# A change to a kernel

A Trainium2 kernel in raw Bass. Each change is traced through the code before it is run; then its result is given, and at the end why.

## The inputs

The reference program's inputs, by name, type and shape:

~~~text
x: float32 [4, 256, 256]
fside_BxSxS_0: float32 [4, 256, 256]
cond_512: float32 [4, 64]
L0_cond_w: float32 [256]
L0_cond_u: float32 [256]
L0_ffn_weight1: bfloat16 [704, 256]
L0_ffn_weight2: bfloat16 [704, 256]
L0_ffn_weight3: bfloat16 [256, 704]
L1_cond_w: float32 [256]
L1_cond_u: float32 [256]
L1_ffn_router_w: float32 [256, 8]
L1_ffn_gate_w: float32 [8, 256, 256]
L1_ffn_up_w: float32 [8, 256, 256]
L1_ffn_down_w: float32 [8, 256, 256]
L1_ffn_shared_gate_w: float32 [256, 256]
L1_ffn_shared_up_w: float32 [256, 256]
L1_ffn_shared_down_w: float32 [256, 256]
L2_cond_w: float32 [256]
L2_cond_u: float32 [256]
L2_ffn_w_gate: float32 [1024, 256]
L2_ffn_w_up: float32 [1024, 256]
L2_ffn_w_down: float32 [256, 1024]
L2_ffn_ln_weight: float32 [1024]
L3_cond_w: float32 [256]
L3_cond_u: float32 [256]
L3_ffn_ln1_w: float32 [256]
L3_ffn_ln2_w: float32 [256]
L3_ffn_wq: float32 [256, 2048]
L3_ffn_wk: float32 [256, 2048]
L3_ffn_wv: float32 [256, 2048]
L3_ffn_wo: float32 [2048, 256]
L3_ffn_gate_w: float32 [16, 256]
L3_ffn_eg_w: float32 [16, 176, 256]
L3_ffn_eu_w: float32 [16, 176, 256]
L3_ffn_ed_w: float32 [16, 256, 176]
L3_ffn_sg_w: float32 [352, 256]
L3_ffn_su_w: float32 [352, 256]
L3_ffn_sd_w: float32 [256, 352]
~~~

## The kernel

This version passes the check below. Parts that the changes do not touch are left out, as marked.

~~~python
from contextlib import ExitStack
import concourse.bass as bass
from concourse import mybir
F32 = mybir.dt.float32
F32R = mybir.dt.float32r
BF16 = mybir.dt.bfloat16
ALU = mybir.AluOpType
ACT = mybir.ActivationFunctionType
AX = mybir.AxisListType
P = 128
BATCH, SEQ, D = 4, 256, 256
T = BATCH * SEQ
KD = D // P
W = 512
NCH = KD * T // W
LAYERS = 4
ROUND = 12582912.0
# ... lines 18 to 31 left out
class Kit:
    def __init__(self, nc):
        self.nc, self.numbers = nc, []
# ... lines 35 to 42 left out
    k.X = sb("X", [P, KD, T], F32)
    k.XC = sb("XC", [P, KD, T], F32)
    k.ONES = sb("ONES", [P, P], F32)
    k.IDB = sb("IDB", [P, P], BF16)
    k.IDF = sb("IDF", [P, P], F32)
# ... lines 48 to 100 left out
class GainVector:
    def __init__(self, v, k, c):
        self.v, self.k, self.c, self.slot = v, k, c, gain_slot(c)
        self.layer, self.j = gain_layer(c)
        self.at = 2 * c
# ... lines 106 to 124 left out
    def add(self):
# ... lines 126 to 150 left out
def cond_scalar(act, k, s, XH=None):
    for n, j in enumerate(ORDER):
        if s.res is not None:
            act.wait_ge(s.res, n + 1)
        if n >= 2:
            act.wait_ge(s.xc, n - 1)
        act.activation(s.SG[:, n % 2], chunk(k.X[:], j), ACT.Sigmoid).then_inc(s.sig, 1)
# ... lines 158 to 161 left out
def cond_high(act, k, s, XH, n):
    act.wait_ge(s.xc, n + 1)
    act.activation(chunk(XH[:], ORDER[n]), chunk(k.XC[:], ORDER[n]), ACT.Copy).then_inc(s.xh, 1)
def cond_vector(v, k, s, par, acc=None, XH=None, XL=None):
    def residual(n):
        j = ORDER[n]
        v.tensor_tensor(chunk(k.X[:], j), chunk(k.X[:], j), acc[j][:], ALU.add).then_inc(s.res, 1)
    def low(n):
        v.wait_ge(s.xh, n + 1)
        v.tensor_tensor(chunk(XL[:], ORDER[n]), chunk(k.XC[:], ORDER[n]), chunk(XH[:], ORDER[n]).bitcast(F32),
                        ALU.subtract).then_inc(s.xl, 1)
    if acc is not None:
        residual(0)
        residual(1)
    for n, j in enumerate(ORDER):
        if acc is not None and n + 2 < NCH:
            residual(n + 2)
        v.wait_ge(s.sig, n + 1)
        v.tensor_tensor(chunk(k.XC[:], j), s.SG[:, n % 2], chunk(k.GAIN[:, par], j), ALU.mult).then_inc(s.xc, 1)
        if XL is not None and n >= 1:
            low(n - 1)
# ... lines 183 to 190 stand in the diff
        self.xh = sem(f"xh_{name}")
        self.xl = sem(f"xl_{name}")
def layer0(nc, k, io):
    b12, b3 = COLS12 // BLOCK, COLS3 // BLOCK
    NPAIR = 2 * len(F0_TILES)
    NSTEP = len(NF4_FROM)
    RING = 3
    nb12, nb3 = -(-COLS12 // W), -(-COLS3 // W)
    with ExitStack() as ctx:
        def sb(name, shape, dt):
            return ctx.enter_context(nc.sbuf_tensor(name, shape, dt))
        def sem(name):
            return k.numbered(name)
        banks = k.banks
        half_banks = [b[:].bitcast(BF16) for b in banks]
# ... lines 206 to 235 left out
        XH = sb("XH0", [P, KD, T], F32R)
        XL = sb("XL0", [P, KD, T], F32R)
        S = sb("S0", [P, 2, W], F32)
        H = sb("H0", [P, 2, W], F32)
        scal_d = nc.dram_tensor("block_max", (3 * NB,), BF16).ap()
        deq_d = nc.dram_tensor("block_scale", (3 * NB,), BF16).ap()
        cond = Cond("l0", sb, sem, residual=False)
        with nc.sbuf_tensor("STEP", [P, RING, COLS12], BF16) as STEP:
# ... lines 244 to 343 left out
        def _(v):
# ... lines 345 to 347 left out
            v.tensor_reduce(bm[:, 0:b12], blocks(W12, BLOCK), AX.X, ALU.max,
                            apply_absolute_value=True).then_inc(bmax, 1)
            v.tensor_reduce(bm[:, b12:], blocks(W3, BLOCK), AX.X, ALU.max,
                            apply_absolute_value=True).then_inc(bmax, 1)
# ... lines 352 to 467 left out
        def _(pe):
# ... lines 469 to 507 left out
            def up(q):
# ... lines 509 to 512 left out
                pe.wait_ge(cond.xl, 2 * (n + 1))
                if q >= 2:
                    pe.wait_ge(hmul, q - 1)
                for o in range(2):
                    for i, (h, part) in enumerate([(0, XH), (0, XL), (1, XH), (1, XL)]):
                        mm = pe.matmul(banks[2 * (q % 2) + o][:], WT12[:, h, o * FF0 + f0:o * FF0 + f0 + P],
                                       part[:, h, n * W:(n + 1) * W], start=(i == 0), stop=(i == 3))
                mm.then_inc(gate_up, 1)
            def down(q):
# ... lines 522 to 525 left out
                for m in range(KD):
                    for part in (HH, HL):
                        mm = pe.matmul(acc[2 * m + n][:], WT3[0:size, f, m * P:(m + 1) * P], part[0:size, q % 4],
                                       start=(f == 0 and part is HH), stop=(f == len(F0_TILES) - 1 and part is HL))
                mm.then_inc(down0, 1)
            for q in range(NPAIR + 2):
                if q < NPAIR:
                    up(q)
# ... lines 534 to 539 stand in the diff
UP1, DOWN1 = KD * F1, 2 * KD * F1
TILES1 = (T + E1 * (P - 1)) // P
RING1 = 3
FIRST_GAIN1 = 2 * NCH
def gain_pieces():
    for c in range(FIRST_GAIN1, LAYERS * NCH):
        for what in ("den", "num", "add", "divide"):
            yield c, what
PIECES1 = list(gain_pieces())
STEPS1 = 4
# ... lines 550 to 555 stand in the diff
        def sb(name, shape, dt):
            return ctx.enter_context(nc.sbuf_tensor(name, shape, dt))
        def sem(name):
            return k.numbered(name)
        banks = k.banks
        acc = [banks[4 + j] for j in range(NCH)]
# ... lines 562 to 586 left out
        XTOK = sb("XTOK1", [P, NT, D], F32)
        XIN = sb("XIN1", [P, RING1, D], F32)
        XT = sb("XT1", [P, 2, KD * P], F32)
        SS = sb("SS1", [P, 2, W], F32)
        HS = sb("HS1", [P, 4, W], F32)
        ST = sb("ST1", [P, 2, F1], F32)
# ... lines 593 to 606 stand in the diff
        lg = banks[6][:, 0:NT * E1].rearrange("p (t e) -> p t e", e=E1)
        rank = banks[7][:, 0:NT * E1].rearrange("p (t e) -> p t e", e=E1)
        total = banks[7][:, NT * E1:(NT + 1) * E1]
        shared_banks = [(banks[4], banks[5]), (banks[0], banks[1])]
# ... lines 611 to 614 left out
        block = ctx.enter_context(nc.Block())
        @block.sync
        def _(sp):
            sp.dma_start(RW[:], io["l1_router"]).then_inc(r_in, 16)
# ... lines 619 to 624 stand in the diff
            def load(j):
                if j >= RING1:
                    sp.wait_ge(xt_turned, j - RING1 + 1)
                sp.dma_start(XIN[:, j % RING1], xs_d[j * P:(j + 1) * P]).then_inc(x_in[j % RING1], 16)
            sp.wait_ge(scat, 16 * NT)
            for j in range(RING1):
                load(j)
            for j in range(TILES1):
                if j + RING1 < TILES1:
# ... lines 634 to 639 stand in the diff
            for e in range(E1):
                pool.memset(PRIO[:, e:e + 1], float(E1 - e)).then_inc(consts, 1)
            pool.memset(ONE8[:], 1.0).then_inc(consts, 1)
            pool.memset(ALL[:], 1.0).then_inc(consts, 1)
            pool.memset(BEFORE[:], 1.0).then_inc(made, 1)
            pool.wait_ge(made, 2)
# ... lines 646 to 653 left out
            for t in range(NT):
                pool.wait_ge(xtok, t + 1)
                pool.indirect_dma_start(xs_d, bass.IndirectOffsetOnAxis(ap=SLOT[:, t:t + 1], axis=0), XTOK[:, t],
                                        None).then_inc(scat, 16)
            for c in range(FIRST_GAIN1 + 2, LAYERS * NCH):
# ... lines 659 to 664 stand in the diff
        @block.scalar
        def _(act):
            cond_scalar(act, k, cond)
# ... lines 668 to 671 left out
            for t in range(NT):
                act.activation(XTOK[:, t], banks[t // 2][:, (t % 2) * D:(t % 2 + 1) * D], ACT.Copy,
                               scale=score[:, t:t + 1]).then_inc(xtok, 1)
            for q in range(4):
# ... lines 676 to 678 left out
                act.activation(SS[:, q % 2], shared_banks[q % 2][0][:], ACT.Silu).then_inc(s_silu, 1)
            def turn(j):
# ... lines 681 to 683 left out
                act.activation(XT[:, j % 2], banks[2][:, 0:KD * P], ACT.Copy).then_inc(xt, 1)
            def product(j):
                act.wait_ge(h_turned, j + 1)
                if j >= 2:
                    act.wait_ge(down, j - 1)
                act.activation(HF[:, j % 2], banks[3][:, 0:F1], ACT.Copy).then_inc(hf, 1)
            def result(j):
                act.wait_ge(down, j + 1)
                if j >= RING1:
                    act.wait_ge(y_out[j % RING1], 16 * (j // RING1))
                act.activation(YO[:, j % RING1], banks[4 + j % 2][:, 0:D], ACT.Copy).then_inc(y, 1)
            turn(0)
            for j in range(TILES1):
                if j + 1 < TILES1:
                    turn(j + 1)
                act.wait_ge(up, j + 1)
                if j >= 2:
                    act.wait_ge(h, j - 1)
                act.activation(ST[:, j % 2], banks[j % 2][:, 0:F1], ACT.Silu).then_inc(silu, 1)
                if j >= 1:
# ... lines 704 to 709 stand in the diff
        @block.vector
        def _(v):
            cond_vector(v, k, cond, 1, acc)
            v.wait_ge(logits, 1)
            v.tensor_reduce(top[:], lg, AX.X, ALU.max).then_inc(rt, 1)
# ... lines 715 to 720 left out
            v.tensor_reduce(kmax[:], KEY[:], AX.X, ALU.max).then_inc(rt, 1)
# ... lines 722 to 724 left out
            v.tensor_scalar(need[:], total, 63.5, 1.0 / P, ALU.add, ALU.mult).then_inc(pos, 1)
            v.wait_ge(pos, 1)
            v.tensor_scalar(tiles[:], need[:], ROUND, ROUND, ALU.add, ALU.subtract).then_inc(pos, 1)
            v.wait_ge(pos, 2)
            v.tensor_tensor_scan(ends[:], ONE8[:], tiles[:], 0.0, ALU.mult, ALU.add).then_inc(pos, 1)
            v.wait_ge(pos, 3)
            v.tensor_tensor(begin[:], ends[:], tiles[:], ALU.subtract).then_inc(pos, 1)
# ... lines 732 to 734 left out
            v.scalar_tensor_tensor(AT[:], over_tokens(begin[:]), float(P), rank, ALU.mult, ALU.add).then_inc(pos, 1)
            v.wait_ge(pos, 5)
            v.tensor_reduce(which[:], PAST[:], AX.X, ALU.add).then_inc(pos, 1)
# ... lines 738 to 740 left out
            v.tensor_reduce(place[:], AT[:], AX.X, ALU.add).then_inc(pos, 1)
# ... lines 742 to 744 left out
            def piece(c, what):
# ... lines 746 to 748 left out
                elif what == "num":
                    g.num_scans()
                elif what == "add":
                    g.add()
                else:
                    g.divide()
            for q in range(STEPS1):
                v.wait_ge(s_silu, q + 1)
                v.tensor_tensor(HS[:, q], SS[:, q % 2], shared_banks[q % 2][1][:], ALU.mult).then_inc(s_h, 1)
                piece(*PIECES1[q])
            for j in range(TILES1):
                v.wait_ge(silu, j + 1)
                if j >= 2:
                    v.wait_ge(h_turned, j - 1)
# ... lines 763 to 768 stand in the diff
            pe.wait_ge(r_in, 16)
            for t in range(NT):
                for i in range(KD):
                    mm = pe.matmul(lg[:, t], k.XC[:, i, t * P:(t + 1) * P], RW[:, i], start=(i == 0), stop=(i == KD - 1))
            mm.then_inc(logits, 1)
            for t in range(NT):
                for i in range(KD):
                    mm = pe.transpose(banks[t // 2][:, (t % 2) * D + i * P:(t % 2) * D + (i + 1) * P],
                                      k.XC[:, i, t * P:(t + 1) * P], k.IDF[:])
# ... lines 778 to 802 left out
            def turn(j):
# ... lines 804 to 830 left out
            def tile_down(j, at):
# ... lines 832 to 838 left out
                mm.then_inc(down, 1)
# ... lines 840 to 842 left out
            turn(0)
            for j in range(TILES1):
                if j + 1 < TILES1:
                    turn(j + 1)
                at[j] = pe.value_load(EID[0:1, j:j + 1], min_val=0, max_val=(E1 - 1) * WCOLS1)
                tile_up(j, at[j])
                if j >= 1:
# ... lines 850 to 855 stand in the diff
            for m in range(KD):
                for n in range(2):
                    if m == 0:
                        pe.wait_ge(y, TILES1 - (TILES1 - 1 - n) % 2)
                    else:
                        pe.wait_ge(k.g_done, LAYERS * NCH)
# ... lines 862 to 865 left out
            for t in range(NT):
                pe.wait_ge(y_in[t], 16)
                for m in range(KD):
# ... lines 869 to 876 stand in the diff
        def sb(name, shape, dt):
            return ctx.enter_context(nc.sbuf_tensor(name, shape, dt))
        def sem(name):
# ... lines 880 to 894 stand in the diff
        KG = sb("KG2", [P, NT], F32)
        KU = sb("KU2", [P, NT], F32)
        S = sb("S2", [P, 2, W], F32)
        H = sb("H2", [P, NT, FF2], F32)
# ... lines 899 to 905 stand in the diff
        m2r = sb("m2r2", [P, NT], F32)
        s2 = sb("s2_2", [P, NT], F32)
        i2 = sb("i2_2", [P, NT], F32)
# ... lines 909 to 1113 stand in the diff
EPS3 = 1e-6
class Norm:
    def __init__(self, name, sb, sem, XH, XL, HN, col):
        self.XH, self.XL, self.HN, self.col = XH, XL, HN, col
        self.SQ = sb(f"SQ_{name}", [P, KD, T], F32)
        self.ms = sb(f"ms_{name}", [P, T // P], F32)
        self.rt = sb(f"rt_{name}", [P, T // P], F32)
        self.rstd = sb(f"rstd_{name}", [P, T // P], F32)
        self.sq, self.sums, self.mean, self.root, self.rec, self.spread, self.xn, self.xh, self.xl = [
            sem(f"{n}_{name}") for n in "sq sums mean root rec spread xn xh xl".split()]
    def squares(self, act, k):
        for h in range(KD):
            act.activation(self.SQ[:, h], k.XC[:, h], ACT.Square).then_inc(self.sq, 1)
    def scalar(self, act, k):
        act.wait_ge(self.mean, 1)
        act.activation(self.rt[:], self.ms[:], ACT.Sqrt).then_inc(self.root, 1)
        for n in range(NCH):
            act.wait_ge(self.xn, n + 1)
            j = ORDER[n]
            act.activation(chunk(self.XH[:], j), chunk(self.HN[:], j), ACT.Copy).then_inc(self.xh, 1)
    def vector(self, v, k, LN):
        v.wait_ge(self.sums, 1)
        v.tensor_scalar(self.ms[:], k.banks[0][:, 0:T // P], 1.0 / D, EPS3, ALU.mult, ALU.add).then_inc(self.mean, 1)
        v.wait_ge(self.root, 1)
        v.reciprocal(self.rstd[:], self.rt[:]).then_inc(self.rec, 1)
# ... lines 1139 to 1181 left out
def layer3_cond(nc, k):
    with ExitStack() as ctx:
        cond = Cond("l3", lambda n, s, d: ctx.enter_context(nc.sbuf_tensor(n, s, d)),
                    lambda n: ctx.enter_context(nc.semaphore(n)), residual=True)
# ... lines 1186 to 1193 left out
def layer3_attention(nc, k, io):
    scale = float(HD) ** -0.5
    with ExitStack() as ctx:
        def sb(name, shape, dt):
            return ctx.enter_context(nc.sbuf_tensor(name, shape, dt))
        def sem(name):
            return ctx.enter_context(nc.semaphore(name))
        banks = k.banks
        XH = sb("XH3", [P, KD, T], F32R)
        XL = sb("XL3", [P, KD, T], F32R)
        HN = sb("HN3", [P, KD, T], F32)
        LN = sb("LN3", [P, 2, KD], F32)
        RAW = sb("RAW3", [P, 2, 4 * GCOL], F32)
# ... lines 1207 to 1215 left out
        mx = sb("mx3", [P, 2, 2], F32)
# ... lines 1217 to 1222 left out
        raw_in = [sem("raw_in0_3"), sem("raw_in1_3")]
# ... lines 1224 to 1275 left out
        def _(act):
# ... lines 1277 to 1283 left out
            def body(g, u, r):
                for kind, n, at in steps_of(g):
# ... lines 1286 to 1290 left out
                    if kind == "S":
                        q = 8 * g + n
                        act.wait_ge(negmax, q + 1)
                        for i, (a, b) in enumerate(((0, P), (P, 3 * P))):
                            act.activation(EX[:, s, a:b], EX[:, s, a:b], ACT.Exp, bias=nm[:, s, i:i + 1],
                                           scale=scale, accum_out=rs[:, s, i:i + 1]).then_inc(expd, 1)
# ... lines 1297 to 1313 left out
        def _(v):
# ... lines 1315 to 1320 left out
            def body(g, u, r):
                for kind, n, to in steps_of(g):
# ... lines 1323 to 1327 left out
                    if kind == "S":
# ... lines 1329 to 1331 left out
                        for i, (a, b) in enumerate(((0, P), (P, 3 * P))):
                            v.tensor_tensor_reduce(EX[:, s, a:b], banks[2 + s][:, a:b], MASK[:, 2 * P - (b - a):],
                                                   1.0, NEG, ALU.add, ALU.max,
                                                   accum_out=mx[:, s, i:i + 1]).then_inc(rowmax, 1)
# ... lines 1336 to 1358 left out
        def _(pe):
            norm.tensor(pe, k)
            def project(g, slot, n):
# ... lines 1362 to 1378 left out
                else:
                    head, c2 = (0, n) if n < 4 else (1, n - 8)
                    half = c2 % 2
# ... lines 1382 to 1387 left out
            def output(slot, n, heads):
                m, half = n // 2, n % 2
# ... lines 1390 to 1456 left out
    at, end = c * P, min((c + 1) * P, TAILS3)
# ... lines 1458 to 1468 left out
class Packed:
    TWS = 3
    def __init__(self, nc, k, sb, sem, weights, routed_d, XH, XL):
        self.k, self.weights, self.routed_d, self.X = k, weights, routed_d, (XH, XL)
        self.RAW = sb("RAW_l4", [P, 2, 3 * GC3], F32)
        self.WH = sb("WH_l4", [P, 2, 3 * GC3], F32R)
        self.WL = sb("WL_l4", [P, 2, 3 * GC3], F32R)
        self.TW = sb("TW_l4", [P, self.TWS, T], F32)
        self.S = sb("S_l4", [P, 2, W], F32)
        self.B = sb("B_l4", [P, 2, W], F32)
        self.H = sb("H_l4", [P, 2, W], F32)
        self.HH = sb("HH_l4", [P, 4, W], F32R)
        self.HL = sb("HL_l4", [P, 4, W], F32R)
        self.raw_in = [sem(f"raw_in{n}_l4") for n in range(2)]
        self.tw_in = [sem(f"tw_in{n}_l4") for n in range(self.TWS)]
        self.raw_count, self.tw_count = {}, {}
        self.tw_one, self.w_high, self.w_low, self.gate_up, self.silu, self.upped, self.hidden, self.h_high, \
            self.h_low, self.down = [sem(n + "_l4") for n in
                                     "tw_one w_high w_low gate_up silu upped hidden h_high h_low down".split()]
        raw, tw = [0, 0], [0] * self.TWS
        for i in range(UNITS3):
            n = 2 if i < PAIRS3 else 2 * sum(len(list(pieces(2 * (i - PAIRS3) + f))) for f in range(len(chunks_of(i))))
            raw[i % 2] += 16 * n
            self.raw_count[i] = raw[i % 2]
        for w in range(1, SETS3):
            tw[w % self.TWS] += 16 * (2 if w < PAIRS3 else len(list(pieces(w - PAIRS3))))
            self.tw_count[w] = tw[w % self.TWS]
# ... lines 1496 to 1523 left out
        for at, n, pair, which in parts:
# ... lines 1525 to 1582 left out
    def vector(self, v):
        def product(q):
            rows = STEPS3[q][3]
            v.wait_ge(self.silu, q + 1)
            v.wait_ge(self.upped, q + 1)
            if q >= 2:
                v.wait_ge(self.h_high, q - 1)
                v.wait_ge(self.h_low, q - 1)
            v.tensor_tensor(self.H[0:rows, q % 2], self.S[0:rows, q % 2], self.B[0:rows, q % 2],
                            ALU.mult).then_inc(self.hidden, 1)
# ... lines 1593 to 1637 left out
def layer3_experts(nc, k, io):
    NT = T // P
    with ExitStack() as ctx:
        def sb(name, shape, dt):
            return ctx.enter_context(nc.sbuf_tensor(name, shape, dt))
        def sem(name):
            return ctx.enter_context(nc.semaphore(name))
        banks = k.banks
        XH = sb("XH4", [P, KD, T], F32R)
        XL = sb("XL4", [P, KD, T], F32R)
        HN = sb("HN4", [P, KD, T], F32)
# ... lines 1649 to 1658 left out
        routed_d = nc.dram_tensor("routed4", (EXPERTS3 + 1, T), F32).ap()
        norm = Norm("l3b", sb, sem, XH, XL, HN, 1)
        ex = Packed(nc, k, sb, sem, io["l3_experts"], routed_d, XH, XL)
        r_in, ln_in, logits, rt, ex_, turned, rows, sent = [
# ... lines 1663 to 1749 left out
def store(nc, k, io):
    with ExitStack() as ctx:
        added = ctx.enter_context(nc.semaphore("added"))
        owned = ctx.enter_context(nc.semaphore("owned"))
        sent = ctx.enter_context(nc.semaphore("sent"))
        block = ctx.enter_context(nc.Block())
        @block.vector
        def _(v):
            for n, j in enumerate(ORDER):
                v.tensor_tensor(chunk(k.XC[:], j), chunk(k.XC[:], j), k.banks[4 + j][:], ALU.add).then_inc(owned, 1)
                v.wait_ge(owned, n + 1)
                v.tensor_tensor(chunk(k.X[:], j), chunk(k.X[:], j), chunk(k.XC[:], j), ALU.add).then_inc(added, 1)
        @block.sync
        def _(sp):
            for n, j in enumerate(ORDER):
                sp.wait_ge(added, n + 1)
                sp.dma_start(io["out"][:, j * W:(j + 1) * W], chunk(k.X[:], j)).then_inc(sent, 16)
            sp.wait_ge(sent, 16 * NCH)
def build(nc, io):
    with ExitStack() as kept:
        k = Kit(nc)
        make_kept(nc, k, lambda name, shape, dt: kept.enter_context(nc.sbuf_tensor(name, shape, dt)))
        k.banks = [kept.enter_context(nc.psum_tensor(f"bank{i}", [P, W], F32)) for i in range(8)]
        with ExitStack() as ctx:
# ... lines 1774 to 1779 stand in the diff
        layer3_attention(nc, k, io)
        layer3_experts(nc, k, io)
        store(nc, k, io)
def kernel(**inputs):
# ... lines 1784 to 1787 left out
    def features(x):
        x = x.reshape(-1, x.shape[-1]).T
        return x.reshape(-1, P, x.shape[-1]).transpose(1, 0, 2)
    def rows(x):
        return x.reshape(-1, P, x.shape[-1]).transpose(1, 0, 2)
# ... lines 1793 to 1835 left out
    io = {name: nc.dram_tensor(name, x.shape, mybir.dt.from_np(x.dtype), kind="ExternalInput").ap()
          for name, x in host.items()}
    io["out"] = nc.dram_tensor("out", (P, KD * T), F32, kind="ExternalOutput").ap()
# ... lines 1839 to 1842 left out
~~~

## The check

Each version is built for the chip and then run in the instruction-level simulator with its race detector on. The run must end, and the outputs must be finite and agree with the reference within bounds. A version can fail by a data race, a semaphore race, a deadlock, NaN or inf, wrong values, a read of memory that it has not written, or a refusal by the build. The simulator fills memory that was never written with NaN and refuses most reads of bytes that still belong to an earlier tile.

## Change 1, to the kernel above

~~~diff
--- before.py
+++ after.py
@@ -183,8 +183,8 @@
     if XL is not None:
         low(NCH - 1)
 class Cond:
-    def __init__(self, name, sb, sem, residual):
-        self.SG = sb(f"SG_{name}", [P, 2, W], F32)
+    def __init__(self, name, sb, sem, residual, SG=None):
+        self.SG = sb(f"SG_{name}", [P, 2, W], F32) if SG is None else SG
         self.res = sem(f"res_{name}") if residual else None
         self.sig = sem(f"sig_{name}")
         self.xc = sem(f"xc_{name}")
@@ -534,6 +534,8 @@
                 if q >= 2:
                     down(q - 2)
 LAG = 2
+FF2 = 1024
+CHUNKS2 = FF2 // P
 E1 = 8
 F1 = 256
 WCOLS1 = 3 * KD * F1
@@ -550,6 +552,17 @@
 def pieces_after(j):
     left = len(PIECES1) - STEPS1
     return PIECES1[STEPS1 + left * j // TILES1:STEPS1 + left * (j + 1) // TILES1]
+def make_ternary(nc, k, sb):
+    k.WT2 = sb("WT2", [P, 3, KD * FF2], BF16)
+    k.KW2 = sb("KW2", [P, 3], F32)
+    k.SW2 = sb("SW2", [P, 3], F32)
+    k.absum2 = sb("absum2", [P, 3], F32)
+def magnitude_tile(m):
+    return 1 + 4 * m
+def mean_tile(m):
+    return 2 + 4 * m
+def keep_tile(m):
+    return 4 + 4 * m
 def layer1(nc, k, io):
     NT = T // P
     with ExitStack() as ctx:
@@ -593,14 +606,16 @@
         HT = sb("HT1", [P, 2, F1], F32)
         HF = sb("HF1", [P, 2, F1], F32)
         YO = sb("YO1", [P, RING1, D], F32)
-        YG = sb("YG1", [P, NT, D], F32)
+        YG = XTOK
+        RAW = sb("RAW2", [P, KD * FF2], F32)
         xs_d = nc.dram_tensor("sorted_x", (TILES1 * P, D), F32).ap()
         ys_d = nc.dram_tensor("sorted_y", (TILES1 * P, D), F32).ap()
-        cond = Cond("l1", sb, sem, residual=True)
+        cond = Cond("l1", sb, sem, residual=True, SG=SS)
         (r_in, ws_in, we_in, zeros, zeroed, made, consts, logits, turned, rt, sc, xtok, hot_sum, pos, scat, xt_turned, xt,
          s_up, s_silu, s_h, up, silu, h, h_turned, hf, down, y, acc_sum) = [sem(n + "_1") for n in """r_in ws_in we_in zeros zeroed made
             consts logits turned route score xtok hot_sum pos scat xt_turned xt s_up s_silu s_h up silu h h_turned hf down y
             acc_sum""".split()]
+        (raw_in, absd, wmean, factor, rounded, tern) = [sem(n + "_1") for n in "raw_in absd wmean factor rounded tern".split()]
         x_in = [sem(f"x_in{i}_1") for i in range(RING1)]
         y_out = [sem(f"y_out{i}_1") for i in range(RING1)]
         y_in = [sem(f"y_in{t}_1") for t in range(NT)]
@@ -619,6 +634,7 @@
             sp.dma_start(WS[:], io["l1_experts"][0]).then_inc(ws_in, 16)
             sp.dma_start(WE[:].rearrange("p (e c) -> p e c", e=E1),
                          io["l1_experts"][1:].rearrange("e p c -> p e c")).then_inc(we_in, 16)
+            sp.dma_start(RAW[:], io["l2_w"][:, 0]).then_inc(raw_in, 16)
             sp.wait_ge(made, 1)
             sp.dma_start(xs_d.rearrange("(j p) d -> p j d", p=P),
                          ZERO[:].rearrange("p (o d) -> p o d", o=1).to_broadcast([P, TILES1, D])).then_inc(zeroed, 16)
@@ -634,6 +650,10 @@
                     load(j + RING1)
                 sp.wait_ge(y, j + 1)
                 sp.dma_start(ys_d[j * P:(j + 1) * P], YO[:, j % RING1]).then_inc(y_out[j % RING1], 16)
+                for m in range(1, 3):
+                    if j == keep_tile(m - 1) - 2:
+                        sp.wait_ge(tern, m)
+                        sp.dma_start(RAW[:], io["l2_w"][:, m]).then_inc(raw_in, 16)
         @block.gpsimd
         def _(pool):
             pool.memset(ZERO[:], 0.0).then_inc(made, 1)
@@ -659,6 +679,7 @@
                 gain_pool(pool, k, c)
             for n in range(RING1):
                 pool.wait_ge(y_out[n], 16 * len(range(n, TILES1, RING1)))
+            pool.wait_ge(absd, 3)
             for t in range(NT):
                 pool.indirect_dma_start(YG[:, t], None, ys_d, bass.IndirectOffsetOnAxis(ap=SLOT[:, t:t + 1], axis=0)
                                         ).then_inc(y_in[t], 16)
@@ -704,6 +725,17 @@
                     product(j - 1)
                 if j >= 2:
                     result(j - 2)
+                for m in range(3):
+                    if j == magnitude_tile(m):
+                        act.wait_ge(scat, 16 * NT)
+                        act.wait_ge(raw_in, 16 * (m + 1))
+                        if m >= 1:
+                            act.wait_ge(absd, m)
+                        act.activation(XTOK[:].rearrange("p t d -> p (t d)"), RAW[:], ACT.Abs,
+                                       accum_out=k.absum2[:, m:m + 1]).then_inc(absd, 1)
+                    if j == keep_tile(m):
+                        act.wait_ge(rounded, 2 * (m + 1))
+                        act.activation(k.WT2[:, m], RAW[:], ACT.Copy, bias=-ROUND).then_inc(tern, 1)
             product(TILES1 - 1)
             result(TILES1 - 2)
             result(TILES1 - 1)
@@ -763,6 +795,17 @@
                 v.tensor_tensor(HT[:, j % 2], ST[:, j % 2], banks[j % 2][:, F1:2 * F1], ALU.mult).then_inc(h, 1)
                 for c, what in pieces_after(j):
                     piece(c, what)
+                for m in range(3):
+                    if j == mean_tile(m):
+                        v.wait_ge(wmean, m + 1)
+                        v.tensor_scalar(k.KW2[:, m:m + 1], banks[6][:, m:m + 1], 1.0 / (D * FF2), 1e-5, ALU.mult,
+                                        ALU.max).then_inc(factor, 1)
+                        v.wait_ge(factor, 2 * m + 1)
+                        v.reciprocal(k.SW2[:, m:m + 1], k.KW2[:, m:m + 1]).then_inc(factor, 1)
+                        v.wait_ge(factor, 2 * m + 2)
+                        v.tensor_scalar(RAW[:], RAW[:], k.SW2[:, m:m + 1], ROUND, ALU.mult, ALU.add).then_inc(rounded, 1)
+                        v.wait_ge(rounded, 2 * m + 1)
+                        v.tensor_scalar(RAW[:], RAW[:], ROUND - 1.0, ROUND + 1.0, ALU.max, ALU.min).then_inc(rounded, 1)
         @block.tensor
         def _(pe):
             pe.wait_ge(cond.xc, NCH)
@@ -850,6 +893,11 @@
                     tile_turn(j - 1)
                 if j >= 2:
                     tile_down(j - 2, at[j - 2])
+                for m in range(3):
+                    if j == mean_tile(m):
+                        pe.wait_ge(absd, m + 1)
+                        pe.matmul(banks[6][:, m:m + 1], k.ONES[:], k.absum2[:, m:m + 1], start=True,
+                                  stop=True).then_inc(wmean, 1)
             tile_turn(TILES1 - 1)
             tile_down(TILES1 - 2, at[TILES1 - 2])
             tile_down(TILES1 - 1, at[TILES1 - 1])
@@ -869,8 +917,7 @@
                     mm = pe.matmul(acc[2 * m + t // 4][:, (t % 4) * P:(t % 4 + 1) * P], YG[:, t, m * P:(m + 1) * P],
                                    k.IDF[:], start=False, stop=(t % 4 == 3), skip_group_check=True)
             mm.then_inc(acc_sum, 1)
-FF2 = 1024
-CHUNKS2 = FF2 // P
+HALF2 = T // P // 2
 def layer2(nc, k, io):
     NT = T // P
     with ExitStack() as ctx:
@@ -880,15 +927,12 @@
             return k.numbered(name)
         banks = k.banks
         half_banks = [b[:].bitcast(BF16) for b in banks]
-        RAW = sb("RAW2", [P, 3, KD * FF2], F32)
-        WT = sb("WT2", [P, 3, KD * FF2], BF16)
+        WT, KW = k.WT2, k.KW2
         LNW = sb("LNW2", [P, FF2], F32)
-        absum = sb("absum2", [P, 3], F32)
-        KW = sb("KW2", [P, 3], F32)
-        SW = sb("SW2", [P, 3], F32)
-        Q32 = sb("Q32_2", [P, NT, D], F32)
+        EPS = sb("EPS2", [P, 1], F32)
+        Q32 = sb("Q32_2", [P, 2, HALF2 * D], F32)
         QB = sb("QB2", [P, NT, D], BF16)
-        QT = sb("QT2", [P, KD, T], BF16)
+        QT = sb("QT2", [P, 2, KD, W], BF16)
         AM = sb("AM2", [P, NT], F32)
         AR = sb("AR2", [P, NT], F32)
         SX = sb("SX2", [P, NT], F32)
@@ -899,7 +943,6 @@
         SQ = sb("SQ2", [P, FF2], F32)
         ss = sb("ss2", [P, NT], F32)
         mx = sb("mx2", [P, NT], F32)
-        ms = sb("ms2", [P, NT], F32)
         rt = sb("rt2", [P, NT], F32)
         rstd = sb("rstd2", [P, NT], F32)
         m2 = sb("m22", [P, NT], F32)
@@ -909,205 +952,241 @@
         HQ = sb("HQ2", [P, 2, FF2], BF16)
         HT = sb("HT2", [P, 2, FF2], BF16)
         OT = sb("OT2", [P, 2, D], F32)
-        cond = Cond("l2", sb, sem, residual=True)
-        (w_in, down_in, ln_in, absd, wmean, wsc, wclip, tern, turn, amx, sx, q32, qclip, qb, turnq, qt, gate_up, silu,
-         hid, sq, lnd, hmx, post, root, hr, hc, hq, turnh, ht, down, ot) = [sem(n + "_2") for n in """w_in down_in
-            ln_in absd wmean wsc wclip tern turn amx sx q32 qclip qb turnq qt gate_up silu hid sq lnd hmx post root hr hc
-            hq turnh ht down ot""".split()]
-        turno, dround, dclip = sem("turno_2"), sem("dround_2"), sem("dclip_2")
+        cond = Cond("l2", sb, sem, residual=True, SG=S)
+        (ln_in, made, turn, amx, sx, q32, qb, turnq, qt, gate_up, silu, hid, sq, lnd, hmx, post, root, hr, hq, turnh, ht,
+         down, ot, turno) = [sem(n + "_2") for n in """ln_in made turn amx sx q32 qb turnq qt gate_up silu hid sq lnd hmx post
+            root hr hq turnh ht down ot turno""".split()]
+        token_banks = [(banks[0], banks[1]), (banks[5], banks[7])]
+        def turnh_bank(u):
+            return half_banks[5] if u < HALF2 else half_banks[u % 2]
+        def down_bank(u):
+            return banks[7][:, (u % 2) * D:(u % 2 + 1) * D] if u < HALF2 else banks[2 + u % 2][:, 0:D]
+        def tokens(n):
+            return slice(n * HALF2, (n + 1) * HALF2)
         block = ctx.enter_context(nc.Block())
         @block.sync
         def _(sp):
-            for m in range(3):
-                sp.dma_start(RAW[:, m], io["l2_w"][:, m]).then_inc(w_in if m < 2 else down_in, 16)
             sp.dma_start(LNW[:], io["l2_ln"].to_broadcast([P, FF2])).then_inc(ln_in, 16)
         @block.gpsimd
         def _(pool):
-            pool.wait_ge(wsc, 2)
-            pool.tensor_scalar(RAW[:, 2], RAW[:, 2], SW[:, 2:3], ROUND, ALU.mult, ALU.add).then_inc(dround, 1)
-            pool.wait_ge(dround, 1)
-            pool.tensor_scalar(RAW[:, 2], RAW[:, 2], ROUND - 1.0, ROUND + 1.0, ALU.max, ALU.min).then_inc(dclip, 1)
+            pool.memset(EPS[:], 1e-6).then_inc(made, 1)
             pool.wait_ge(ln_in, 16)
             for t in range(NT):
                 pool.wait_ge(sq, t + 1)
                 pool.tensor_tensor(H[:, t], H[:, t], LNW[:], ALU.mult).then_inc(lnd, 1)
-        def squares(act, t):
-            act.wait_ge(hid, 2 * t + 2)
-            if t >= 1:
-                act.wait_ge(sq, t)
-            act.activation(SQ[:], H[:, t], ACT.Square, accum_out=ss[:, t:t + 1]).then_inc(sq, 1)
         @block.scalar
         def _(act):
             cond_scalar(act, k, cond)
-            act.wait_ge(w_in, 32)
-            for m in range(3):
-                if m == 2:
-                    act.wait_ge(down_in, 16)
-                act.activation(H[:, 2 * m:2 * m + 2].rearrange("p a b -> p (a b)"), RAW[:, m], ACT.Abs,
-                               accum_out=absum[:, m:m + 1]).then_inc(absd, 1)
-            act.wait_ge(qclip, 1)
-            act.activation(QB[:], Q32[:], ACT.Copy, bias=-ROUND).then_inc(qb, 1)
-            for h in range(KD):
-                act.wait_ge(turnq, h + 1)
-                act.activation(QT[:, h], half_banks[4 + h], ACT.Copy).then_inc(qt, 1)
-            for m in range(2):
-                act.wait_ge(wclip, m + 1)
-                act.activation(WT[:, m], RAW[:, m], ACT.Copy, bias=-ROUND).then_inc(tern, 1)
-            act.wait_ge(sx, 5)
-            for t in range(NT):
+            def turned_back(n):
+                act.wait_ge(turnq, n + 1)
+                act.activation(QT[:, n].rearrange("p h t -> p (h t)"), half_banks[4 + 2 * n], ACT.Copy).then_inc(qt, 1)
+            def gates(t):
                 for nh in range(2):
                     q = 2 * t + nh
                     act.wait_ge(gate_up, q + 1)
                     if q >= 2:
                         act.wait_ge(hid, q - 1)
                     act.activation(S[:, nh], banks[2 * nh][:], ACT.Silu, scale=KG[:, t:t + 1]).then_inc(silu, 1)
+            def squares(t):
+                act.wait_ge(hid, 2 * t + 2)
                 if t >= 1:
-                    squares(act, t - 1)
-            squares(act, NT - 1)
-            act.wait_ge(dclip, 1)
-            act.activation(WT[:, 2], RAW[:, 2], ACT.Copy, bias=-ROUND).then_inc(tern, 1)
-            act.wait_ge(post, 1)
-            act.activation(rt[:], ms[:], ACT.Sqrt).then_inc(root, 1)
-            for t in range(NT + 1):
-                if t < NT:
-                    act.wait_ge(hc, t + 1)
-                    if t >= 2:
-                        act.wait_ge(turnh, t - 1)
-                    act.activation(HQ[:, t % 2], H[:, t], ACT.Copy, bias=-ROUND).then_inc(hq, 1)
-                if t >= 1:
-                    act.wait_ge(turnh, t)
-                    if t >= 3:
-                        act.wait_ge(down, t - 2)
-                    act.activation(HT[:, (t - 1) % 2], half_banks[(t - 1) % 2], ACT.Copy).then_inc(ht, 1)
+                    act.wait_ge(sq, t)
+                act.activation(SQ[:], H[:, t], ACT.Square, accum_out=ss[:, t:t + 1]).then_inc(sq, 1)
+            def roots(n):
+                act.wait_ge(made, 1)
+                act.wait_ge(sq, (n + 1) * HALF2)
+                act.activation(rt[:, tokens(n)], ss[:, tokens(n)], ACT.Sqrt, bias=EPS[:], scale=1.0 / FF2).then_inc(root, 1)
+            def product_turned(u):
+                act.wait_ge(turnh, u + 1)
+                if u >= 2:
+                    act.wait_ge(down, u - 1)
+                act.activation(HT[:, u % 2], turnh_bank(u), ACT.Copy).then_inc(ht, 1)
+            turned_back(0)
+            act.wait_ge(sx, 5)
+            gates(0)
+            turned_back(1)
+            for t in range(1, HALF2):
+                if t == 1:
+                    act.wait_ge(sx, 10)
+                gates(t)
+                squares(t - 1)
+            squares(HALF2 - 1)
+            roots(0)
+            for t in range(HALF2, NT):
+                gates(t)
+                if t > HALF2:
+                    squares(t - 1)
+                product_turned(t - HALF2)
+            squares(NT - 1)
+            roots(1)
+            for u in range(HALF2, NT):
+                product_turned(u)
         @block.vector
         def _(v):
             cond_vector(v, k, cond, 0, [banks[4 + j] for j in range(NCH)])
-            for b in range(4):
-                v.wait_ge(turn, b + 1)
-                v.tensor_reduce(AM[:, 2 * b:2 * b + 2], banks[b][:].rearrange("p (t d) -> p t d", d=D), AX.X,
-                                ALU.max, apply_absolute_value=True).then_inc(amx, 1)
-            v.wait_ge(amx, 4)
-            v.tensor_scalar(AM[:], AM[:], 1e-5, None, ALU.max).then_inc(sx, 1)
-            v.wait_ge(sx, 1)
-            v.reciprocal(AR[:], AM[:]).then_inc(sx, 1)
-            v.wait_ge(sx, 2)
-            v.tensor_scalar(SX[:], AR[:], 127.0, None, ALU.mult).then_inc(sx, 1)
-            v.wait_ge(sx, 3)
-            for t in range(NT):
-                v.tensor_scalar(Q32[:, t], banks[t // 2][:, (t % 2) * D:(t % 2 + 1) * D], SX[:, t:t + 1], ROUND,
-                                ALU.mult, ALU.add).then_inc(q32, 1)
-            v.wait_ge(q32, NT)
-            v.tensor_scalar(Q32[:], Q32[:], ROUND - 128.0, ROUND + 127.0, ALU.max, ALU.min).then_inc(qclip, 1)
-            v.wait_ge(wmean, 1)
-            v.tensor_scalar(KW[:], banks[7][:, 0:3], 1.0 / (D * FF2), 1e-5, ALU.mult, ALU.max).then_inc(wsc, 1)
-            v.wait_ge(wsc, 1)
-            v.reciprocal(SW[:], KW[:]).then_inc(wsc, 1)
-            v.tensor_scalar(KG[:], AM[:], KW[:, 0:1], 1.0 / 127.0, ALU.mult, ALU.mult).then_inc(sx, 1)
-            v.tensor_scalar(KU[:], AM[:], KW[:, 1:2], 1.0 / 127.0, ALU.mult, ALU.mult).then_inc(sx, 1)
-            v.wait_ge(wsc, 2)
-            for m in range(2):
-                v.tensor_scalar(RAW[:, m], RAW[:, m], SW[:, m:m + 1], ROUND, ALU.mult, ALU.add).then_inc(wsc, 1)
-                v.wait_ge(wsc, 3 + m)
-                v.tensor_scalar(RAW[:, m], RAW[:, m], ROUND - 1.0, ROUND + 1.0, ALU.max, ALU.min).then_inc(wclip, 1)
+            for n in range(2):
+                half = tokens(n)
+                for b in range(2):
+                    at = HALF2 * n + 2 * b
+                    v.wait_ge(turn, 2 * n + b + 1)
+                    v.tensor_reduce(AM[:, at:at + 2], token_banks[n][b][:].rearrange("p (t d) -> p t d", d=D), AX.X,
+                                    ALU.max, apply_absolute_value=True).then_inc(amx, 1)
+                v.wait_ge(amx, 2 * n + 2)
+                v.tensor_scalar(AM[:, half], AM[:, half], 1e-5, None, ALU.max).then_inc(sx, 1)
+                v.wait_ge(sx, 5 * n + 1)
+                v.reciprocal(AR[:, half], AM[:, half]).then_inc(sx, 1)
+                v.wait_ge(sx, 5 * n + 2)
+                v.tensor_scalar(SX[:, half], AR[:, half], 127.0, None, ALU.mult).then_inc(sx, 1)
+                v.wait_ge(sx, 5 * n + 3)
+                for i in range(HALF2):
+                    t = n * HALF2 + i
+                    v.tensor_scalar(Q32[:, n, i * D:(i + 1) * D], token_banks[n][i // 2][:, (i % 2) * D:(i % 2 + 1) * D],
+                                    SX[:, t:t + 1], ROUND, ALU.mult, ALU.add).then_inc(q32, 1)
+                v.wait_ge(q32, (n + 1) * HALF2)
+                v.tensor_scalar(QB[:, half].rearrange("p t d -> p (t d)"), Q32[:, n], ROUND + 127.0, ROUND, ALU.min,
+                                ALU.subtract).then_inc(qb, 1)
+                v.tensor_scalar(KG[:, half], AM[:, half], KW[:, 0:1], 1.0 / 127.0, ALU.mult, ALU.mult).then_inc(sx, 1)
+                v.tensor_scalar(KU[:, half], AM[:, half], KW[:, 1:2], 1.0 / 127.0, ALU.mult, ALU.mult).then_inc(sx, 1)
             def maxima(t):
                 v.wait_ge(lnd, t + 1)
                 v.tensor_reduce(mx[:, t:t + 1], H[:, t], AX.X, ALU.max, apply_absolute_value=True).then_inc(hmx, 1)
-            v.wait_ge(sx, 5)
-            for t in range(NT):
+            def hidden(t):
                 for nh in range(2):
                     q = 2 * t + nh
                     v.wait_ge(silu, q + 1)
                     v.scalar_tensor_tensor(H[:, t, nh * W:(nh + 1) * W], banks[2 * nh + 1][:], KU[:, t:t + 1],
                                            S[:, nh], ALU.mult, ALU.mult).then_inc(hid, 1)
+            def factors(n):
+                half = tokens(n)
+                v.wait_ge(root, n + 1)
+                v.reciprocal(rstd[:, half], rt[:, half]).then_inc(post, 1)
+                v.wait_ge(post, 6 * n + 1)
+                v.wait_ge(hmx, (n + 1) * HALF2)
+                v.tensor_tensor(m2[:, half], mx[:, half], rstd[:, half], ALU.mult).then_inc(post, 1)
+                v.wait_ge(post, 6 * n + 2)
+                v.tensor_scalar(m2[:, half], m2[:, half], 1e-5, None, ALU.max).then_inc(post, 1)
+                v.wait_ge(post, 6 * n + 3)
+                v.reciprocal(m2r[:, half], m2[:, half]).then_inc(post, 1)
+                v.wait_ge(post, 6 * n + 4)
+                v.scalar_tensor_tensor(s2[:, half], m2r[:, half], 127.0, rstd[:, half], ALU.mult, ALU.mult).then_inc(post, 1)
+                v.tensor_scalar(i2[:, half], m2[:, half], KW[:, 2:3], 1.0 / 127.0, ALU.mult, ALU.mult).then_inc(post, 1)
+                v.wait_ge(post, 6 * n + 6)
+            def rounds(u):
+                v.tensor_scalar(H[:, u], H[:, u], s2[:, u:u + 1], ROUND, ALU.mult, ALU.add).then_inc(hr, 1)
+                v.wait_ge(hr, u + 1)
+                if u >= 2:
+                    v.wait_ge(turnh, u - 1)
+                v.tensor_scalar(HQ[:, u % 2], H[:, u], ROUND + 127.0, ROUND, ALU.min, ALU.subtract).then_inc(hq, 1)
+            def out(u):
+                v.wait_ge(down, u + 1)
+                if u >= 2:
+                    v.wait_ge(turno, u - 1)
+                v.tensor_scalar(OT[:, u % 2], down_bank(u), i2[:, u:u + 1], None, ALU.mult).then_inc(ot, 1)
+            for t in range(HALF2):
+                hidden(t)
                 if t >= 2:
                     maxima(t - 2)
+            maxima(HALF2 - 2)
+            maxima(HALF2 - 1)
+            factors(0)
+            rounds(0)
+            for t in range(HALF2, NT):
+                hidden(t)
+                if t + 1 < NT:
+                    rounds(t - HALF2 + 1)
+                if t >= HALF2 + 2:
+                    maxima(t - 2)
+                if t >= HALF2 + 1:
+                    out(t - HALF2 - 1)
             maxima(NT - 2)
+            out(HALF2 - 1)
             maxima(NT - 1)
-            v.tensor_scalar(ms[:], ss[:], 1.0 / FF2, 1e-6, ALU.mult, ALU.add).then_inc(post, 1)
-            v.wait_ge(root, 1)
-            v.reciprocal(rstd[:], rt[:]).then_inc(post, 1)
-            v.wait_ge(post, 2)
-            v.wait_ge(hmx, NT)
-            v.tensor_tensor(m2[:], mx[:], rstd[:], ALU.mult).then_inc(post, 1)
-            v.wait_ge(post, 3)
-            v.tensor_scalar(m2[:], m2[:], 1e-5, None, ALU.max).then_inc(post, 1)
-            v.wait_ge(post, 4)
-            v.reciprocal(m2r[:], m2[:]).then_inc(post, 1)
-            v.wait_ge(post, 5)
-            v.scalar_tensor_tensor(s2[:], m2r[:], 127.0, rstd[:], ALU.mult, ALU.mult).then_inc(post, 1)
-            v.tensor_scalar(i2[:], m2[:], KW[:, 2:3], 1.0 / 127.0, ALU.mult, ALU.mult).then_inc(post, 1)
-            v.wait_ge(post, 7)
-            def out(t):
-                v.wait_ge(down, t + 1)
-                if t >= 2:
-                    v.wait_ge(turno, t - 1)
-                v.tensor_scalar(OT[:, t % 2], banks[2 + t % 2][:, 0:D], i2[:, t:t + 1], None, ALU.mult).then_inc(ot, 1)
-            for t in range(NT):
-                v.tensor_scalar(H[:, t], H[:, t], s2[:, t:t + 1], ROUND, ALU.mult, ALU.add).then_inc(hr, 1)
-                v.wait_ge(hr, t + 1)
-                v.tensor_scalar(H[:, t], H[:, t], ROUND - 128.0, ROUND + 127.0, ALU.max, ALU.min).then_inc(hc, 1)
-                if t >= 2:
-                    out(t - 2)
+            factors(1)
+            for u in range(HALF2, NT):
+                rounds(u)
+                if u >= HALF2 + 2:
+                    out(u - 2)
             out(NT - 2)
             out(NT - 1)
         @block.tensor
         def _(pe):
-            pe.wait_ge(cond.xc, NCH)
-            for t in range(NT):
+            for n in range(2):
+                pe.wait_ge(cond.xc, 2 * (n + 1))
+                for i in range(HALF2):
+                    t = n * HALF2 + i
+                    for h in range(KD):
+                        at = (i % 2) * D + h * P
+                        mm = pe.transpose(token_banks[n][i // 2][:, at:at + P], k.XC[:, h, t * P:(t + 1) * P], k.IDF[:])
+                    if i % 2:
+                        mm.then_inc(turn, 1)
+            def turn_back(n):
+                pe.wait_ge(qb, n + 1)
                 for h in range(KD):
-                    mm = pe.transpose(banks[t // 2][:, (t % 2) * D + h * P:(t % 2) * D + (h + 1) * P],
-                                      k.XC[:, h, t * P:(t + 1) * P], k.IDF[:])
-                if t % 2:
-                    mm.then_inc(turn, 1)
-            pe.wait_ge(absd, 3)
-            pe.matmul(banks[7][:, 0:3], k.ONES[:], absum[:], start=True, stop=True).then_inc(wmean, 1)
-            pe.wait_ge(qb, 1)
-            for h in range(KD):
-                for t in range(NT):
-                    mm = pe.transpose(half_banks[4 + h][:, t * P:(t + 1) * P], QB[:, t, h * P:(h + 1) * P], k.IDB[:])
+                    for i in range(HALF2):
+                        t = n * HALF2 + i
+                        mm = pe.transpose(half_banks[4 + 2 * n][:, h * W + i * P:h * W + (i + 1) * P],
+                                          QB[:, t, h * P:(h + 1) * P], k.IDB[:])
                 mm.then_inc(turnq, 1)
-            pe.wait_ge(qt, 2)
-            pe.wait_ge(tern, 2)
-            for t in range(NT):
+            def gates(t):
                 for nh in range(2):
                     q = 2 * t + nh
                     if q >= 2:
                         pe.wait_ge(hid, q - 1)
                     for o in range(2):
                         for h in range(KD):
-                            mm = pe.matmul(banks[2 * nh + o][:], QT[:, h, t * P:(t + 1) * P],
+                            mm = pe.matmul(banks[2 * nh + o][:], QT[:, t // HALF2, h, (t % HALF2) * P:(t % HALF2 + 1) * P],
                                            WT[:, o, h * FF2 + nh * W:h * FF2 + (nh + 1) * W],
                                            start=(h == 0), stop=(h == KD - 1))
                     mm.then_inc(gate_up, 1)
-            pe.wait_ge(hid, 2 * NT)
-            pe.wait_ge(tern, 3)
-            def back(t):
-                pe.wait_ge(ot, t + 1)
+            def turn_hidden(u):
+                pe.wait_ge(hq, u + 1)
+                if u >= 1 if u < HALF2 else u >= HALF2 + 2:
+                    pe.wait_ge(ht, u if u < HALF2 else u - 1)
+                if u == HALF2:
+                    pe.wait_ge(hid, 2 * NT)
+                for c in range(CHUNKS2):
+                    mm = pe.transpose(turnh_bank(u)[:, c * P:(c + 1) * P], HQ[:, u % 2, c * P:(c + 1) * P], k.IDB[:])
+                mm.then_inc(turnh, 1)
+            def product(u):
+                pe.wait_ge(ht, u + 1)
+                if u >= 2:
+                    pe.wait_ge(ot, u - 1)
+                for c in range(CHUNKS2):
+                    mm = pe.matmul(down_bank(u), HT[:, u % 2, c * P:(c + 1) * P], WT[:, 2, c * D:(c + 1) * D],
+                                   start=(c == 0), stop=(c == CHUNKS2 - 1))
+                mm.then_inc(down, 1)
+            def back(u):
+                pe.wait_ge(ot, u + 1)
+                if u == HALF2:
+                    pe.wait_ge(ht, HALF2)
                 for h in range(KD):
-                    mm = pe.transpose(banks[4 + 2 * h + t // 4][:, (t % 4) * P:(t % 4 + 1) * P],
-                                      OT[:, t % 2, h * P:(h + 1) * P], k.IDF[:])
+                    mm = pe.transpose(banks[4 + 2 * h + u // HALF2][:, (u % HALF2) * P:(u % HALF2 + 1) * P],
+                                      OT[:, u % 2, h * P:(h + 1) * P], k.IDF[:])
                 mm.then_inc(turno, 1)
-            def product(t):
-                pe.wait_ge(ht, t + 1)
-                if t >= 2:
-                    pe.wait_ge(ot, t - 1)
-                for c in range(CHUNKS2):
-                    mm = pe.matmul(banks[2 + t % 2][:, 0:D], HT[:, t % 2, c * P:(c + 1) * P],
-                                   WT[:, 2, c * D:(c + 1) * D], start=(c == 0), stop=(c == CHUNKS2 - 1))
-                mm.then_inc(down, 1)
-            for t in range(NT + 2):
-                if t < NT:
-                    pe.wait_ge(hq, t + 1)
-                    if t >= 2:
-                        pe.wait_ge(ht, t - 1)
-                    for c in range(CHUNKS2):
-                        mm = pe.transpose(half_banks[t % 2][:, c * P:(c + 1) * P], HQ[:, t % 2, c * P:(c + 1) * P],
-                                          k.IDB[:])
-                    mm.then_inc(turnh, 1)
-                if 1 <= t <= NT:
-                    product(t - 1)
-                if t >= 2:
-                    back(t - 2)
+            turn_back(0)
+            pe.wait_ge(qt, 1)
+            gates(0)
+            turn_back(1)
+            for t in range(1, HALF2):
+                gates(t)
+            pe.wait_ge(qt, 2)
+            for t in range(HALF2, NT):
+                gates(t)
+                turn_hidden(t - HALF2)
+                if t >= HALF2 + 1:
+                    product(t - HALF2 - 1)
+                if t >= HALF2 + 2:
+                    back(t - HALF2 - 2)
+            product(HALF2 - 1)
+            back(HALF2 - 2)
+            back(HALF2 - 1)
+            for u in range(HALF2, NT + 2):
+                if u < NT:
+                    turn_hidden(u)
+                if HALF2 + 1 <= u <= NT:
+                    product(u - 1)
+                if u >= HALF2 + 2:
+                    back(u - 2)
 HEADS, HD = 16, 128
 GROUPS = HEADS // 2
 GCOL = 512
@@ -1774,6 +1853,7 @@
             make_gain(nc, k, lambda name, shape, dt: ctx.enter_context(nc.sbuf_tensor(name, shape, dt)),
                       lambda name: ctx.enter_context(nc.semaphore(name)))
             layer0(nc, k, io)
+            make_ternary(nc, k, lambda name, shape, dt: ctx.enter_context(nc.sbuf_tensor(name, shape, dt)))
             layer1(nc, k, io)
             layer2(nc, k, io)
             layer3_cond(nc, k)
~~~

### Trace

1. The hunks, in order.
- `Cond` takes an outside `SG`.
- `FF2` and `CHUNKS2` move up.
- `make_ternary` adds WT2 [P,3,2048] bf16, KW2, SW2 and absum2. `magnitude_tile` = 1, 5, 9; `mean_tile` = 2, 6, 10; `keep_tile` = 4, 8, 12.
- layer1: YG aliases XTOK, SG aliases SS, new RAW [P,2048] fp32, semaphores raw_in, absd, wmean, factor, rounded, tern.
- SP loads RAW before the loop, then again at j = 2 and j = 6 after `tern`.
- Pool waits `absd` 3 before the gathers into YG.
- ScalarE: Abs of RAW into XTOK, and a Copy of RAW into WT2.
- VectorE: KW2, SW2, and the rounding of RAW.
- PE: a ones-matmul into `banks[6][:, m]`.
- layer2 is split into token halves, SG aliases S, with `token_banks` (0,1) and (5,7), `turnh_bank`, `down_bank` and EPS.
- `build` calls `make_ternary`.

2. Counts. TILES1 = (1024 + 8·127)//128 = 15, NT = 8, HALF2 = 4. All three tile functions stay below 15.

3. RAW chain in layer1; is there a cycle? At j=2 SP waits `y` 3, stores tile 2, then waits `tern` 1. ScalarE issues `result(2)` at j=4, then waits `rounded` 2 and raises `tern`. By then it has issued `turn(5)`, and SP issued `load(5)` at the top of j=2. VectorE raises `rounded` at j=2 after `wmean` 1, which PE raises at j=2 after `absd` 1 from ScalarE j=1. For m=1, ScalarE at j=5 waits `raw_in` 32, issued after `tern` 1. Its `turn(6)` before that needs `load(6)`, which SP issues at j=3, right after the RAW DMA. At j=6 SP waits `y` 7 and `tern` 2, both from ScalarE j=8, where `turn(9)` needs `load(9)`, issued at the top of SP j=6. ScalarE j=9 needs `load(10)` from SP j=7. No cycle forms. Each RAW load follows `tern` m, which follows the Abs that waited on the previous load, so `raw_in` has one DMA in flight.

4. RAW and XTOK. The in-place rounding follows the Abs read through `absd`, `wmean` and `factor`. The Abs write to XTOK waits `scat` 128, the end of the scatters that read it, and `act.wait_ge(absd, m)` orders the repeats. The gathers wait `absd` 3. Sizes agree at 8·256 = 2048.

5. Bank 6 in layer1. It holds `lg`, read by routing before SLOT exists; `absd` 1 lies behind `scat`, hence behind routing. PE writes column m+1 after `absd` m+2, which follows `tern` m+1 and VectorE's read of column m. The final `acc[2]` writes for m=1 wait `k.g_done`. Pieces run to tile 14, after VectorE's j=10 block with its `factor` waits. The increment of `g_done` and the banks used by the gain pieces are left out.

6. SS as SG in layer1. VectorE's last SG read raises `cond.xc` to 4, PE waits that first, and the Silu into SS consumes PE's later bank output; its wait lines (676 to 678) are left out.

7. layer2 opening. PE n=0 waits `cond.xc` 2 and reads tokens 0..511 for both h. ORDER is left out, but layer0's printed `pe.wait_ge(cond.xl, 2 * (n + 1))` before `part[:, h, n * W:...]` shows that pairs of chunks cover one token half. For n=1 PE writes banks 5 and 7 after `cond.xc` 4. The residual reads of banks 4..7 come earlier on VectorE: `residual(3)` is issued at n=1, and the xc at n=3 waits `sig` 4, which waited `res` 4. That closes the overwrite. `turn_back(0)` into bank 4 waits `qb` 1, later still.

8. First gates; are banks 0..3 free? `gates(0)` follows `qt` 1, `turnq` 1, `qb` 1, and `qb` follows `q32` 4, the last reads of banks 0 and 1. ScalarE's Silu waits `sx` 5 for KG[0:4] and `sx` 10 before t=1. VectorE's `hidden(0)` has no `sx` wait any longer; it reads KU[:,0], and `silu` 1 lies behind `sx` 5. `hidden(4)` lies behind `sx` 10 in the same way. S[:, nh] is rewritten after `hid` q−1. S as SG is last read at xc 4, before `turn` and `sx`. Nothing here is open.

9. Counts of `sx` and `post`. There are five increments per half of `sx`, with waits 5n+1..5n+3, and six of `post`. At n=1 the first AM op waits `amx` 4, and the reciprocal after it waits `sx` 6. All increments come from the in-order VectorE queue. `roots(0)` waits `sq` 4 and `made`; the [P,1] bias is written by Pool's memset.

10. Bank 5 as `turnh_bank` for u<4. VectorE's token reads end at `q32` 8, before `qb` 2 and `qt` 2. `turn_hidden(u)` waits `ht` u for u = 1..3. `back(4)` writes banks 5 and 7 after `ht` 4 and `ot` 5; `ot` 5 covers `out(3)`, the last read of bank 7. Banks 4 and 6 were drained at `qt` 1 and 2 before `back(0)`.

11. Bank 7 as `down_bank` for u<4; do two engines meet in it? u=0 uses columns 0:256, u=1 256:512, u=2 0:256, u=3 256:512, on all 128 partitions. PE order: t=5 `product(0)`; t=6 `gates(6)`, `turn_hidden(2)`, `product(1)`, `back(0)`. `product(1)` waits only `ht` 2, since `if u >= 2` skips the `ot` wait. VectorE order: `rounds(0)`; t=4 `hidden(4)`, `rounds(1)`; t=5 `hidden(5)`, `rounds(2)`, `out(0)`. `out(0)` waits `down` 1 and reads bank 7 columns 0:256.

12. What orders `out(0)` and `product(1)`? PE has seen `hid` 12 (`gates(6)`, q=13), which is `hidden(5)`, and `hq` 3, which is `rounds(2)`. Both are issued before `out(0)`. `ht` 2 comes from `product_turned(1)` at ScalarE t=5, after `gates(5)` and `squares(4)`, which know `hid` up to 10. `pe.wait_ge(ot, 1)` arrives only in `back(0)`, after `product(1)`. In the other direction `out(0)` knows only `down` 1. So PE writes columns 256:512 while VectorE may read columns 0:256 of the same bank. Both come after `hq` 3, `product(1)` behind the eight transposes of `turn_hidden(2)`, so an overlap in time is possible too. The Trainium skill, "PSUM — Partial Sum Buffer", states that two engines on one bank × quadrant collide even on disjoint columns, and that guards go by bank, not address. The old code kept these in `banks[2 + t % 2]`, separate banks.

13. The pattern repeats. `product(2)` waits `ot` 1 only, and `out(1)` at VectorE t=6 follows `rounds(3)` (`hq` 4), so it too is unordered with the write. `product(3)` waits `ot` 2 while `out(2)` reads the other half. For u≥4 the banks 2 and 3 alternate behind `hid` 16 and `ot` u−1.

14. Deadlock in layer2? VectorE `rounds(2)` needs `turnh` 1 from PE t=4, which needs `hq` 1. `out(0)` needs `product(0)`, behind `ht` 1 at ScalarE t=4. `out(2)` at t=7 needs `product(2)`, behind `ht` 3 and `ot` 1. All are reachable.

15. Values. min(x, ROUND+127) − ROUND gives integers exact in bf16. The dropped lower clip cannot bind, as |x·scale| ≤ 127. sqrt(ss/1024 + 1e-6) equals the old form. Space: layer1 gains 8 + 12 KiB and drops 8 + 4 KiB, net 8 KiB; the total cannot be formed, with allocations left out.

16. Weighing. The layer1 chain, the aliases and the values close, apart from the left-out lines named above. The open fault is bank 7 in layer2: `product(1)` against `out(0)`, unordered on every schedule, a PSUM bank conflict. A space refusal in layer1 is only possible. The forecast is a data race reported at bank 7.

Verdict before the run: it fails with a data race (chance of passing: 24 in 100).

### Result

The version failed with a data race.

~~~text
PsumBankConflict: PSUM bank conflict (core 0): PE WRITE(bank7) and the earlier DVE READ(bank7) both use PSUM bank 7, partitions 0-31, and nothing orders them: the earlier instruction is DVE instruction #428 and engine PE is only synchronized with DVE instructions through #427.
Prior Instruction I-2843 : DVE TensorScalarPtr wait:S[down_2]>=1 out=[dt.float32@OT2_set:[[512, 128], [1, 256]]] in=[dt.float32@bank7_set:[[512, 128], [1, 256]], dt.float32@i2_2_set:[[8, 128], [1, 1]]] op0=AluOpType.mult reverse0=False op1=AluOpType.bypass reverse1=False apply_transpose=False is_tensor_scalar_addr=False is_scalar_tensor_tensor=False is_tensor_tensor_scan=False negate_second_output=False  update:S[ot_2]++1
Current Instruction I-3060 :  PE Matmult wait:S[ht_2]>=2 out=[dt.float32@bank7_set+256:[[512, 128], [1, 256]]] in=[dt.bfloat16@WT2_set+4096:[[6144, 128], [1, 256]], dt.bfloat16@HT2_set+1024:[[2048, 128], [1, 128]]] start_tensor_calc=True stop_tensor_calc=False tile_size=(128, 128) tile_position=(0, 0) 
~~~

## Trying a fix

Steps 11 to 13 found it: the DVE read is `out(0)` (`down_2` 1, bank 7 from column 0), the PE write is `product(1)` (`ht_2` 2, `bank7_set+256`), and PE knows DVE only through #427. For `u < HALF2`, `product(u)` must wait for `ot` u, not u - 1.

~~~diff
--- before.py
+++ after.py
@@ -1150,6 +1150,6 @@
             def product(u):
                 pe.wait_ge(ht, u + 1)
-                if u >= 2:
-                    pe.wait_ge(ot, u - 1)
+                if u >= 1:
+                    pe.wait_ge(ot, u if u < HALF2 else u - 1)
                 for c in range(CHUNKS2):
                     mm = pe.matmul(down_bank(u), HT[:, u % 2, c * P:(c + 1) * P], WT[:, 2, c * D:(c + 1) * D],
~~~

`product(1)`, `product(2)` and `product(3)` now follow `out(0)`, `out(1)` and `out(2)`, so bank 7 has one user at a time. The risk is a cycle. `out(0)` needs `turnh` 1 and `down` 1, `out(1)` needs `turnh` 2 and `down` 2, and `out(2)` needs `down` 3 and `turno` 1; PE has issued all of them before the matching wait. Space is unchanged. Banks 2 and 3 keep their old counts. A later hidden fault remains possible but none shows in the printed lines. Chance of passing: 88 in 100.

The patched version passed the check.

The pass confirms that the new waits remove the conflict without a deadlock; the patched version was not run on a chip. The patch cures the fault. It gives up the overlap of `product(1)` to `product(3)` with `out(0)` to `out(2)`. No further place to mend shows.

## Why change 1 failed

The Trainium skill, "PSUM — Partial Sum Buffer", decides the case: two engines on one bank × quadrant need an order, even on disjoint columns. The kernel before the change waited only `ot` t−1 as well, but `banks[2 + t % 2]` gave neighbouring products separate banks.

A chip would be harmed where the accesses overlap: that page reports a collision error and wrong reads (not run here).

The trace in hindsight. Steps 11 and 12 decided it, and they hold: PE had no wait on `ot` before `product(1)`. Step 13's further pairs, `product(2)` with `out(1)` and `product(3)` with `out(2)`, are closed in the patched version by the waits on `ot` 2 and 3. Step 8 is wrong that the last read of `S` as `SG`, at `xc` 4, comes before every `turn`: for n=0 PE waits only for `cond.xc` 2, so `turn` 1 and 2 may come first. Its conclusion stands, because the `sx` increments come later in VectorE's in-order queue and ScalarE waits for `sx` 5 before it rewrites `S`. Steps 5, 6, 7 and 15 rested on left-out lines (`g_done`, the SS waits, ORDER, the space total). The patched version keeps those lines, so the check accepts them, and the build's acceptance settles the space doubt.

To carry over. When a change packs two alternating matmul outputs into one PSUM bank and they share a 32-partition quadrant, recheck the waits per bank and quadrant: each PE write must be ordered against another engine's accesses to either half, not only against the reader two steps back.
